# A change to a kernel

A Trainium2 kernel in raw Bass. Each change is traced through the code before it is run; then its result is given, and at the end why.

## The inputs

From the reference program:

~~~python
kernel_name = 'mk_audio_tower_d1_tok_audfeat512_r4_4b8731'
~~~

The reference program's inputs, by name, type and shape:

~~~text
x: float32 [32, 375, 128]
L0_tok_W: float32 [128, 128]
L0_tok_b: float32 [128]
L0_attn_Wu: float32 [384, 128]
L0_attn_bu: float32 [384]
L0_attn_Wv: float32 [384, 128]
L0_attn_bv: float32 [384]
L0_attn_Wo: float32 [128, 384]
L0_attn_bo: float32 [128]
L0_attn_Wp: float32 [128, 1]
L0_attn_bp: float32 [128]
L0_attn_Wl: float32 [3, 128, 128]
L0_attn_bl: float32 [3, 128]
L0_attn_Wr: float32 [384, 128]
L0_attn_br: float32 [384]
L0_ffn_Wg: float32 [128, 8]
L0_ffn_bg: float32 [8]
L0_ffn_W1: float32 [8, 128, 512]
L0_ffn_b1: float32 [8, 512]
L0_ffn_W2: float32 [8, 512, 128]
L0_ffn_b2: float32 [8, 128]
~~~

## The kernel

This version passes the check below. Parts that the changes do not touch are left out, as marked.

~~~python
from contextlib import ExitStack
import concourse.bass as bass
from concourse import mybir
F32 = mybir.dt.float32
F32R = mybir.dt.float32r
I32 = mybir.dt.int32
U32 = mybir.dt.uint32
ALU = mybir.AluOpType
ACT = mybir.ActivationFunctionType
P = 128
B, L, D = 32, 375, 128
K = 128
LO = L - K + 1
HALF = LO // 2
NB = 2
TOK = NB * LO
T = B // NB
PAIRS = T // 2
CH = 384
MC = CH // P
NE, FF = 8, 512
FC = FF // P
GROUPS = TOK // HALF
LN_EPS = 1e-5
SKEW = LO + HALF
LAGS = 512
Q = 64
QG = 4
GR = CH // QG
IT, GI = NE, GR // NE
M_TOK, M_L0, M_R, M_UVG, M_O, M_END = 0, 128, 512, 896, 1672, 2056
UVG = 2 * CH + NE
# ... lines 33 to 39 stand in the diff
    comb_dram = nc.dram_tensor("comb_dram", [2, NE * GROUPS, HALF], F32).ap()
    with ExitStack() as ctx:
        def sem(name):
            return ctx.enter_context(nc.semaphore(name))
        def in_sbuf(stack):
            return lambda name, shape, dt=F32: stack.enter_context(nc.sbuf_tensor(name, shape, dt))
        bank = [ctx.enter_context(nc.psum_tensor(f"bank{i}", [P, 512], F32)) for i in range(8)]
        sb = in_sbuf(ctx)
        mat_sb = sb("mat_sb", [P, M_END])
        col_sb = sb("col_sb", [P, C_END])
        row_sb = sb("row_sb", [1, UVG])
        centre = sb("centre", [P, P])
        mean_mat = sb("mean_mat", [P, P])
# ... lines 53 to 58 stand in the diff
        lag_stack = ExitStack()
        lb = in_sbuf(lag_stack)
        idx_i = lb("idx_i", [P, LAGS], I32)
# ... lines 62 to 68 stand in the diff
        featT = lb("featT", [P, B])
        coef = lb("coef", [P, 3, B])
# ... lines 71 to 76 stand in the diff
        early = ExitStack()
        eb = in_sbuf(early)
        V = eb("V", [HALF, 2, CH, B])
        first = ExitStack()
        fb = in_sbuf(first)
# ... lines 82 to 103 stand in the diff
        skew = [hb(f"skew{r}", [P, QG, Q + Q + SKEW]) for r in range(TR)]
        ot = [hb(f"ot{q}", [P, 4, LO]) for q in range(3)]
        vst = [hb(f"vst{q}", [HALF, 2, 16, B]) for q in range(3)]
        w1_raw = hb("w1_raw", [P, FF])
        b1_raw = hb("b1_raw", [1, FF])
        third.close()
        early.close()
        w2_hi = sb("w2_hi", [P, NE, FF], F32R)
        w2_lo = sb("w2_lo", [P, NE, FF], F32R)
        uu = [sb(f"uu{s}", [P, MC, TOK]) for s in range(2)]
        oo = [sb(f"oo{s}", [P, MC, TOK]) for s in range(2)]
# ... lines 115 to 123 left out
        lg = sb("lg", [HALF, GROUPS, NE])
        top = sb("top", [HALF, GROUPS, 8])
        topi = sb("topi", [HALF, GROUPS, 8], U32)
        topf = sb("topf", [HALF, GROUPS, 8])
        turn = sb("turn", [P, 1])
        gap = sb("gap", [HALF, GROUPS])
        ed = sb("ed", [HALF, GROUPS])
        es = sb("es", [HALF, GROUPS])
        pr = sb("pr", [HALF, 2, GROUPS])
        oh = sb("oh", [HALF, 2, GROUPS, NE])
        comb = sb("comb", [HALF, NE, GROUPS])
        cT = sb("cT", [NE * GROUPS, HALF])
        cb = [sb(f"cb{s}", [P, NE, TOK]) for s in range(2)]
        staging = ExitStack()
        w2_raw = [in_sbuf(staging)(f"w2_raw{k}", [P, FF]) for k in range(2)]
        staging.close()
# ... lines 140 to 142 left out
        scaled = [sb(f"scaled{r}", [P, TOK]) for r in range(2)]
        acc = [sb(f"acc{s}", [P, TOK]) for s in range(2)]
        mats_in, cols_in, feat_in = sem("mats_in"), sem("cols_in"), sem("feat_in")
        consts = sem("consts")
        iota_done = sem("iota_done")
# ... lines 148 to 153 stand in the diff
        conv_steps, conv_done = sem("conv_steps"), sem("conv_done")
        h_done, xc_done, sq_done, var_done = sem("h_done"), sem("xc_done"), sem("sq_done"), sem("var_done")
        ln_done, y0_done, ys_done = sem("ln_done"), sem("y0_done"), sem("ys_done")
# ... lines 157 to 163 stand in the diff
        v_staged = sem("v_staged")
        toep_mm, toep_out, skew_ready = sem("toep_mm"), sem("toep_out"), sem("skew_ready")
        o_stored = [sem(f"o_stored{q}") for q in range(3)]
        w1_in, w1_mm, w1_hi_done, w1_lo_done = (sem(n) for n in ("w1_in", "w1_mm", "w1_hi_done", "w1_lo_done"))
        w2_in = [sem(f"w2_in{k}") for k in range(2)]
        w2_hi_done, w2_lo_done = sem("w2_hi_done"), sem("w2_lo_done")
        uoh_in = [sem(f"uoh_in{s}") for s in range(2)]
        y_done, att_done, h2_done = sem("y_done"), sem("att_done"), sem("h2_done")
        xc2, sq2_done, var2, ln2, y0s, yss = (sem(n) for n in ("xc2", "sq2_done", "var2", "ln2", "y0s", "yss"))
        nt2_done, w2s, xn2_done, hi2, lo2 = (sem(n) for n in ("nt2_done", "w2s", "xn2_done", "hi2", "lo2"))
        gate_mm, gate_steps, gap_exp, comb_done, combT, cT_done = (
            sem(n) for n in ("gate_mm", "gate_steps", "gap_exp", "comb_done", "combT", "cT_done"))
        comb_stored = [sem(f"comb_stored{s}") for s in range(2)]
        cb_in = [sem(f"cb_in{s}") for s in range(2)]
# ... lines 178 to 184 stand in the diff
            return col_sb[:, c:c + 1]
        block = ctx.enter_context(nc.Block())
# ... lines 187 to 193 stand in the diff
            sp.dma_start(mat_sb[:], mats).then_inc(mats_in, 16)
            sp.dma_start(col_sb[:], cols).then_inc(cols_in, 16)
            sp.dma_start(row_sb[:], rows).then_inc(cols_in, 16)
# ... lines 197 to 236 stand in the diff
                dst = skew[r][0:Q, :, Q:Q + width] if r % 2 == 0 else skew[r][Q:P, :, 0:width]
                src = bass.AP(lag_dram.tensor, lag_dram.offset + QG * g * LAGS, [[1, Q], [LAGS, QG], [1, width]])
                sp.dma_start(dst, src).then_inc(skew_in[r], 16)
            def load_w1(e):
                sp.dma_start(w1_raw[:], w1[:, bass.ds(e, 1)].rearrange("p a n -> p (a n)")).then_inc(w1_in, 16)
                sp.dma_start(b1_raw[:], b1[bass.ds(e, 1), :]).then_inc(w1_in, 16)
# ... lines 243 to 249 stand in the diff
            def toeplitz(i, more):
                for q in range(3):
                    for r in range(TR):
                        if more or q < 2:
                            g = GI * i + 4 * q + r
                            sp.wait_ge(toep_mm, g + 1)
                            load_skew(g + TR, r)
                    sp.wait_ge(toep_out, EV_CR + GI * i + 4 * q + 4)
                    sp.dma_start(o_groups[bass.ds(3 * i + q, 1)].rearrange("a p q l -> (a p) q l"), ot[q][:]
                                 ).then_inc(o_stored[q], 16)
                if more:
                    sp.wait_ge(w1_mm, i + 1)
                    load_w1(i + 1)
            with sp.Fori(0, IT - 1) as i:
# ... lines 264 to 267 left out
            for q in range(3):
                sp.wait_ge(o_stored[q], DMA_CR + 16 * IT)
            def load_uoh(t, s):
                sp.dma_start(uu[s][:], u_dram[bass.ds(t, 1)].rearrange("a p m n -> (a p) m n")).then_inc(uoh_in[s], 16)
                for c in range(MC):
                    sp.dma_start(oo[s][:, c].rearrange("p (b l) -> p b l", b=NB),
                                 o_dram[P * c:P * c + P, bass.ds(NB * t, NB), :]).then_inc(uoh_in[s], 16)
                sp.dma_start(hh[s][:], h_dram[bass.ds(t, 1)].rearrange("a p n -> (a p) n")).then_inc(uoh_in[s], 16)
            def spread_comb(t, s, i):
# ... lines 277 to 281 left out
                flat = bass.AP(comb_dram.tensor, comb_dram.offset + s * NE * TOK, [[0, P], [1, NE * TOK]])
# ... lines 283 to 289 left out
            def tiles(i, prep_last, load):
                for s in range(2):
# ... lines 292 to 299 left out
                    sp.dma_start(out[:, bass.ds(t, 1), :].rearrange("p a n -> p (a n)"), acc[s][:]
                                 ).then_inc(out_stored[s], 16)
            tiles(0, True, True)
            with sp.Fori(1, PAIRS - 1) as i:
                tiles(i, True, True)
            tiles(PAIRS - 1, False, False)
            for s in range(2):
# ... lines 307 to 324 stand in the diff
                        pool.wait_ge(toep_mm, GI * i + 4 * q + 4 - GI)
                    pool.tensor_copy(vst[q][:], V[:, :, bass.ds(48 * i + 16 * q, 16), :]).then_inc(v_staged, 1)
            stage_v(0, True)
            with pool.Fori(1, IT) as i:
                stage_v(i, False)
            def gated(t, s, i):
                pool.wait_ge(uoh_in[s], 80 * (i + 1))
                pool.tensor_tensor(uu[s][:], uu[s][:], oo[s][:], ALU.mult).then_inc(y_done, 1)
            def experts(t, s, i, more, first):
                for e in range(NE):
# ... lines 335 to 342 left out
                    pool.tensor_tensor(acc[s][:], src[:], scaled[e % 2][:], ALU.add).then_inc(added, 1)
                    if e == 4 and more:
# ... lines 345 to 349 left out
            with pool.Fori(1, PAIRS - 1) as i:
                for s in range(2):
                    experts(2 * i + s, s, i, True, False)
            for s in range(2):
                experts(T - 2 + s, s, PAIRS - 1, False, False)
        @block.tensor
        def _(pe):
            def split_product(ps, w_hi_, w_lo_, a_hi, a_lo, start, stop):
# ... lines 358 to 421 stand in the diff
                        pe.wait_ge(w1_in, 32 * i + 32)
                        pe.wait_ge(w1_lo_done, i + W_CR)
                        pe.matmul(bank[4][:], centre[:], w1_raw[:], start=True, stop=False)
                        pe.matmul(bank[4][:], row_mean[:], b1_raw[:], start=False, stop=True).then_inc(w1_mm, 1)
                    pe.wait_ge(skew_ready, GI * i + r + 1)
# ... lines 427 to 429 left out
                    ps = bank[r % 4]
                    for k in range(2):
                        for c in range(QG):
                            mm = pe.matmul(ps[32 * c:32 * c + 32, 0:LO],
                                           vst[r // 4][:, k, QG * (r % 4) + c, :],
                                           skew[r % TR][0:HALF, c, Q + HALF * k:Q + HALF * k + LO],
                                           start=k == 0, stop=k == 1, skip_group_check=True)
                    mm.then_inc(toep_mm, 1)
            with pe.Fori(0, IT) as i:
                toeplitz(i)
            pe.wait_ge(toep_out, EV_CR + GR)
            pe.wait_ge(w1_lo_done, W_CR + NE)
            UP, DOWN, ATT, XC = bank[0:4], bank[4:6], bank[6], bank[7]
            def prep_att(t, s):
                pe.wait_ge(y_done, t + 1)
                if not (isinstance(t, int) and t < 1):
# ... lines 446 to 449 left out
            def prep_xc(t, s):
# ... lines 451 to 453 left out
                pe.matmul(XC[:, 0:TOK], centre[:], h2[s][:], start=True, stop=True).then_inc(xc2, 1)
            def prep_var(t):
                pe.wait_ge(sq2_done, t + 1)
                pe.matmul(ATT[:, 0:TOK], mean_mat[:], sq2[:], start=True, stop=True).then_inc(var2, 1)
            def prep_gate(t, s):
# ... lines 459 to 461 left out
                for q in range(GROUPS):
                    th = hl3[s][:, 0, HALF * q:HALF * q + HALF]
                    tl = hl3[s][:, 1, HALF * q:HALF * q + HALF]
                    ps = ATT[0:HALF, NE * q:NE * q + NE]
# ... lines 466 to 469 left out
            def prep_turn(t):
                pe.wait_ge(comb_done, t + 1)
                pe.transpose(ATT[0:NE * GROUPS, 64:64 + HALF], comb[:].rearrange("p e g -> p (e g)"),
                             ident[0:HALF, 0:HALF]).then_inc(combT, 1)
# ... lines 474 to 516 left out
            with pe.Fori(1, PAIRS - 1) as i:
                for s in range(2):
                    tile(2 * i + s, s)
            tile(T - 2, 0)
            tile(T - 1, 1, prep=False)
            for k in range(NE * FC - LAG, NE * FC):
# ... lines 523 to 594 stand in the diff
                        act.wait_ge(o_stored[r // 4], 16 * i + DMA_CR)
                    act.wait_ge(toep_mm, GI * i + r + 1)
                    act.activation(ot[r // 4][:, r % 4, ::-1], bank[r % 4][:, 0:LO], ACT.Copy).then_inc(toep_out, 1)
                    if r == GI // 2:
                        act.wait_ge(w1_mm, i + 1)
                        act.activation(w1_hi[:, bass.ds(i, 1)].rearrange("p a n -> p (a n)"), bank[4][:], ACT.Copy
                                       ).then_inc(w1_hi_done, 1)
            with act.Fori(0, IT) as i:
                toeplitz(i)
            for e in range(NE):
                act.wait_ge(w2_in[e % 2], 16 * (e // 2) + 16)
                act.activation(w2_hi[:, e], w2_raw[e % 2][:], ACT.Copy).then_inc(w2_hi_done, 1)
            ATT, XC = bank[6], bank[7]
            def prep_sq(t):
                act.wait_ge(xc2, t + 1)
                act.activation(sq2[:], XC[:, 0:TOK], ACT.Square).then_inc(sq2_done, 1)
            def prep_rstd(t):
                act.wait_ge(var2, t + 1)
                act.activation(lnv2[:], ATT[:, 0:TOK], ACT.Ln, bias=eps_col[:]).then_inc(ln2, 1)
                act.wait_ge(ln2, t + 1)
                if not (isinstance(t, int) and t < 1):
                    act.wait_ge(xn2_done, t)
                act.activation(y02[:], lnv2[:], ACT.Exp, scale=-0.5).then_inc(y0s, 1)
                act.wait_ge(y0s, t + 1)
                act.activation(ys2[:], y02[:], ACT.Square).then_inc(yss, 1)
            def prep_hi(t, s):
                act.wait_ge(xn2_done, t + 1)
                if not (isinstance(t, int) and t < 2):
                    act.wait_ge(up_mm, NE * FC * (t - 1))
                act.activation(hl3[s][:, 0], xn2[:], ACT.Copy, bias=1.0).then_inc(hi2, 1)
# ... lines 625 to 627 left out
            def tile(t, s, prep):
                for k in range(NE * FC):
# ... lines 630 to 635 left out
                            prep_hi(t + 1, 1 - s)
                        if k == 23:
                            prep_exp(t + 1)
                    j = NE * FC * t + k
                    act.wait_ge(up_mm, j + 1)
# ... lines 641 to 646 stand in the diff
            prep_exp(0)
            tile(0, 0, True)
            tile(1, 1, True)
            with act.Fori(1, PAIRS - 1) as i:
                for s in range(2):
                    tile(2 * i + s, s, True)
            tile(T - 2, 0, True)
            tile(T - 1, 1, False)
        @block.vector
        def _(dve):
            dve.sem_inc(xn_done, XN_CR)
            dve.sem_inc(w1_lo_done, W_CR)
            dve.memset(eps_col[:], LN_EPS)
            dve.wait_ge(cols_in, 32)
            dve.tensor_scalar(tok_bias[:], col(C_TOKB), 0.1, -3.0, ALU.mult, ALU.add).then_inc(coef_steps, 1)
            dve.wait_ge(iota_done, 2)
            dve.tensor_copy(idx_f[:], idx_i[:]).then_inc(iota_done, 1)
# ... lines 664 to 670 left out
            dve.wait_ge(tau_done, 1)
            tau = coef[:, 0]
            step(dve.tensor_tensor(pw[:, 1], tau, tau, ALU.mult))
            step(dve.tensor_scalar(den[:, 0], tau, 1.0, None, ALU.add))
            for j in range(1, 7):
                step(dve.scalar_tensor_tensor(den[:, j], pw[:, j], 1.0, den[:, j - 1], ALU.add, ALU.mult))
                step(dve.tensor_tensor(pw[:, j + 1], pw[:, j], pw[:, j], ALU.mult))
            step(dve.tensor_scalar(coef[:, 1], pw[:, 7], -1.0, None, ALU.mult))
            step(dve.reciprocal(coef[:, 2], den[:, 6]))
# ... lines 680 to 693 stand in the diff
                    t = 2 * i + s
                    dve.wait_ge(x_in[s], 16 * i + 16)
                    dve.wait_ge(h_done, 2 * t + 2)
                    dve.tensor_copy(tn[s][:], coef[:, :, bass.ds(NB * t, NB)]).then_inc(conv_steps, 1)
                    for b in range(NB):
                        if b == 0:
                            dve.wait_ge(conv_steps, 5 * t + 1)
                        dve.scalar_tensor_tensor(ee[s][:, b], xt[s][:, b, 0:LO - 1], tn[s][:, 1, b:b + 1],
                                                 xt[s][:, b, K:L], ALU.mult, ALU.add).then_inc(conv_steps, 1)
                        dve.tensor_tensor_scan(sc[s][:, b, 0:K], tn[s][:, 0, b:b + 1].to_broadcast([P, K]),
                                               xt[s][:, b, 0:K], 0.0, ALU.mult, ALU.add).then_inc(conv_steps, 1)
                    for b in range(NB):
                        dve.wait_ge(conv_steps, 5 * t + 3 + 2 * b)
# ... lines 707 to 734 stand in the diff
                    dve.wait_ge(skew_in[r % TR], 16 * (3 * i + r // TR) + 16)
                    if r % 2 == 0:
                        ins = dve.tensor_copy(b[Q:P, :, Q:Q + SKEW], b[0:Q, :, 2 * Q:2 * Q + SKEW])
                    else:
                        ins = dve.tensor_copy(b[0:Q, :, Q:Q + SKEW], b[Q:P, :, 0:SKEW])
                    ins.then_inc(skew_ready, 1)
                    if r == GI // 2 + 2:
                        dve.wait_ge(w1_hi_done, i + 1)
                        w = bass.ds(i, 1)
                        dve.tensor_tensor(w1_lo[:, w].rearrange("p a n -> p (a n)"), bank[4][:],
                                          w1_hi[:, w].rearrange("p a n -> p (a n)").bitcast(F32), ALU.subtract
                                          ).then_inc(w1_lo_done, 1)
            with dve.Fori(0, IT) as i:
# ... lines 748 to 752 left out
            ATT, XC = bank[6], bank[7]
            def prep_h2(t, s, i):
                dve.wait_ge(att_done, t + 1)
                dve.wait_ge(uoh_in[s], 80 * (i + 1))
                if not (isinstance(t, int) and t < 2):
                    dve.wait_ge(added, NE * (t - 2) + 1)
                dve.scalar_tensor_tensor(h2[s][:], ATT[:, 0:TOK], col(C_BO), hh[s][:], ALU.add, ALU.add
                                         ).then_inc(h2_done, 1)
            def prep_nt(t):
                dve.wait_ge(yss, t + 1)
                dve.scalar_tensor_tensor(nt2[:], ATT[:, 0:TOK], LN_EPS, ys2[:], ALU.add, ALU.mult).then_inc(nt2_done, 1)
            def prep_w(t):
                dve.wait_ge(nt2_done, t + 1)
                dve.scalar_tensor_tensor(nt2[:], nt2[:], -3.0, y02[:], ALU.add, ALU.mult).then_inc(w2s, 1)
            def prep_xn(t):
# ... lines 768 to 770 left out
                dve.scalar_tensor_tensor(xn2[:], XC[:, 0:TOK], -0.5, nt2[:], ALU.mult, ALU.mult).then_inc(xn2_done, 1)
# ... lines 772 to 776 left out
            route_steps, top_steps = sem("route_steps"), sem("top_steps")
# ... lines 778 to 785 left out
            def prep_index(t):
                dve.wait_ge(top_steps, 8 * t + GROUPS)
# ... lines 788 to 791 left out
            def prep_comb(t):
# ... lines 793 to 798 left out
                dve.tensor_scalar(es[:], ed[:], 1.0, None, ALU.add).then_inc(route_steps, 1)
# ... lines 800 to 802 left out
                dve.tensor_tensor(pr[:, 1], ed[:], pr[:, 0], ALU.mult).then_inc(route_steps, 1)
                for j in range(2):
                    dve.tensor_tensor(oh[:, j], iota_e[0:HALF], bc(topf[:, :, j]), ALU.is_equal).then_inc(route_steps, 1)
                dve.wait_ge(route_steps, S * t + 6)
                for j in range(2):
                    dve.tensor_tensor(oh[:, j], oh[:, j], bc(pr[:, j]), ALU.mult).then_inc(route_steps, 1)
# ... lines 809 to 811 left out
                dve.tensor_tensor(comb[:].rearrange("p e g -> p g e"), oh[:, 0], oh[:, 1], ALU.add).then_inc(comb_done, 1)
            def prep_turn(t):
                dve.wait_ge(combT, t + 1)
                dve.tensor_copy(cT[:], ATT[0:NE * GROUPS, 64:64 + HALF]).then_inc(cT_done, 1)
            def scale(t, e, s, i):
# ... lines 817 to 820 left out
                dve.scalar_tensor_tensor(scaled[e % 2][:], bank[4 + e % 2][:, 0:TOK], col(C_B2 + e), cb[s][:, e],
                                         ALU.add, ALU.mult).then_inc(scaled_done, 1)
# ... lines 823 to 909 left out
~~~

## The check

Each version is built for the chip and then run in the instruction-level simulator with its race detector on. The run must end, and the outputs must be finite and agree with the reference within bounds. A version can fail by a data race, a semaphore race, a deadlock, NaN or inf, wrong values, a read of memory that it has not written, or a refusal by the build. The simulator fills memory that was never written with NaN and refuses most reads of bytes that still belong to an earlier tile.

## Change 1, to the kernel above

~~~diff
--- before.py
+++ after.py
@@ -33,7 +33,6 @@
 C_TOKB, C_WP, C_BP, C_BL, C_BR, C_BO, C_B2, C_END = 0, 1, 2, 3, 6, 9, 10, 18
 def build(nc, x, feat, mats, cols, rows, b1, w1, w2, out):
     h_dram = nc.dram_tensor("h_dram", [T, P, TOK], F32).ap()
-    xn_dram = nc.dram_tensor("xn_dram", [T, P, 2, TOK], F32).ap()
     u_dram = nc.dram_tensor("u_dram", [T, P, MC, TOK], F32).ap()
     lag_dram = nc.dram_tensor("lag_dram", [CH, LAGS], F32).ap()
     o_dram = nc.dram_tensor("o_dram", [CH, B, LO], F32).ap()
@@ -53,6 +52,7 @@
         ident = sb("ident", [P, P])
         row_mean = sb("row_mean", [1, P])
         eps_col = sb("eps_col", [P, 1])
+        one_col = sb("one_col", [P, 1])
         iota_e = sb("iota_e", [P, GROUPS, NE])
         uvg_hi = sb("uvg_hi", [P, UVG], F32R)
         uvg_lo = sb("uvg_lo", [P, UVG], F32R)
@@ -62,7 +62,10 @@
         idx_f = lb("idx_f", [P, LAGS])
         r_h = lb("r_h", [P, LAGS])
         r_sq = lb("r_sq", [P, LAGS])
+        r_ms = lb("r_ms", [P, LAGS])
         r_rms = lb("r_rms", [P, LAGS])
+        w_layer = lb("w_layer", [P, P])
+        b_layer = lb("b_layer", [P, 1])
         r_inv = lb("r_inv", [P, LAGS])
         r_g = lb("r_g", [P, LAGS])
         lag_sb = lb("lag_sb", [P, MC, LAGS])
@@ -71,6 +74,7 @@
         pw = lb("pw", [P, 8, B])
         den = lb("den", [P, 7, B])
         tok_bias = lb("tok_bias", [P, 1])
+        ee = [lb(f"ee{s}", [P, NB, LO - 1]) for s in range(2)]
         lag_stack.close()
         w1_hi = sb("w1_hi", [P, NE, FF], F32R)
         w1_lo = sb("w1_lo", [P, NE, FF], F32R)
@@ -82,22 +86,15 @@
         iota_i = fb("iota_i", [P, GROUPS, NE], I32)
         xt = [fb(f"xt{s}", [P, NB, L]) for s in range(2)]
         tn = [fb(f"tn{s}", [P, 3, NB]) for s in range(2)]
-        ee = [fb(f"ee{s}", [P, NB, LO - 1]) for s in range(2)]
         sc = [fb(f"sc{s}", [P, NB, L]) for s in range(2)]
         ht = [fb(f"ht{s}", [P, TOK]) for s in range(2)]
         sq1 = [fb(f"sq1{s}", [P, TOK]) for s in range(2)]
         lnv1 = [fb(f"lnv1{s}", [P, TOK]) for s in range(2)]
         y01 = [fb(f"y01{s}", [P, TOK]) for s in range(2)]
-        ys1 = [fb(f"ys1{s}", [P, TOK]) for s in range(2)]
-        nt1 = [fb(f"nt1{s}", [P, TOK]) for s in range(2)]
         xn1 = [fb(f"xn1{s}", [P, TOK]) for s in range(2)]
-        hl1 = [fb(f"hl1{s}", [P, 2, TOK], F32R) for s in range(2)]
+        hl1 = [[fb(f"hl1{par}{s}", [P, 2, TOK], F32R) for s in range(2)] for par in range(2)]
+        ut = [fb(f"ut{s}", [P, MC, TOK]) for s in range(2)]
         first.close()
-        second = ExitStack()
-        gb = in_sbuf(second)
-        hl2 = [gb(f"hl2{s}", [P, 2, TOK], F32R) for s in range(2)]
-        ut = [gb(f"ut{s}", [P, MC, TOK]) for s in range(2)]
-        second.close()
         third = ExitStack()
         hb = in_sbuf(third)
         TR = 4
@@ -148,6 +145,7 @@
         z_done, tau_done, coef_steps = sem("z_done"), sem("tau_done"), sem("coef_steps")
         fold_mm, fold_hi, fold_lo = sem("fold_mm"), sem("fold_hi"), sem("fold_lo")
         lag_h, lag_sq, lag_ms, lag_rms = sem("lag_h"), sem("lag_sq"), sem("lag_ms"), sem("lag_rms")
+        lag_copied, lag_staged, lag_r = sem("lag_copied"), sem("lag_staged"), sem("lag_r")
         lag_add, lag_inv, lag_g, lag_mm = sem("lag_add"), sem("lag_inv"), sem("lag_g"), sem("lag_mm")
         lag_out, lag_stored = sem("lag_out"), sem("lag_stored")
         x_in = [sem(f"x_in{s}") for s in range(2)]
@@ -157,7 +155,6 @@
         nt_done, w_done, xn_done = sem("nt_done"), sem("w_done"), sem("xn_done")
         hi_done, lo_done = sem("hi_done"), sem("lo_done")
         stored1 = [sem(f"stored1{s}") for s in range(2)]
-        xn_in = [sem(f"xn_in{s}") for s in range(2)]
         uv_mm, uv_act = sem("uv_mm"), sem("uv_act")
         u_stored = [sem(f"u_stored{s}") for s in range(2)]
         skew_in = [sem(f"skew_in{r}") for r in range(TR)]
@@ -178,7 +175,7 @@
         up_mm, hid_h, hid_l, down_mm = sem("up_mm"), sem("hid_h"), sem("hid_l"), sem("down_mm")
         scaled_done, added = sem("scaled_done"), sem("added")
         out_stored = [sem(f"out_stored{s}") for s in range(2)]
-        H_CR, XN_CR, UV_CR, EV_CR, W_CR, ST_CR, DMA_CR = 4, 2, 7, 4, 1, 32, 16
+        H_CR, XN_CR, XC_CR, UV_CR, UM_CR, EV_CR, W_CR, DMA_CR = 4, 2, 2, 4, 14, 4, 1, 16
         def m(a, n):
             return mat_sb[:, a:a + n]
         def col(c):
@@ -187,7 +184,7 @@
         @block.sync
         def _(sp):
             for s in range(2):
-                sp.sem_inc(stored1[s], ST_CR)
+                sp.sem_inc(stored1[s], DMA_CR)
                 sp.sem_inc(u_stored[s], DMA_CR)
             for q in range(3):
                 sp.sem_inc(o_stored[q], DMA_CR)
@@ -197,40 +194,20 @@
             sp.dma_start(featT[:], feat).then_inc(feat_in, 16)
             for s in range(2):
                 sp.dma_start(xt[s][:], x[:, NB * s:NB * s + NB, :]).then_inc(x_in[s], 16)
+            def store_h(g):
+                for s in range(2):
+                    t = 2 * g + s
+                    sp.wait_ge(h_done, H_CR + 2 * t + 2)
+                    sp.dma_start(h_dram[bass.ds(t, 1)].rearrange("a p n -> (a p) n"), ht[s][:]).then_inc(stored1[s], 16)
+            with sp.Fori(0, PAIRS - 1) as g:
+                for s in range(2):
+                    t = 2 * g + s
+                    sp.wait_ge(conv_done, 2 * t + 2)
+                    sp.dma_start(xt[s][:], x[:, bass.ds(NB * (t + 2), NB), :]).then_inc(x_in[s], 16)
+                store_h(g)
+            store_h(PAIRS - 1)
             sp.wait_ge(lag_out, MC)
             sp.dma_start(lag_dram.rearrange("(m p) n -> p m n", p=P), lag_sb[:]).then_inc(lag_stored, 16)
-            def tokens(i, more):
-                for s in range(2):
-                    t = 2 * i + s
-                    if more:
-                        sp.wait_ge(conv_done, 2 * t + 2)
-                        sp.dma_start(xt[s][:], x[:, bass.ds(NB * (t + 2), NB), :]).then_inc(x_in[s], 16)
-                for s in range(2):
-                    t = 2 * i + s
-                    sp.wait_ge(h_done, H_CR + 2 * t + 2)
-                    sp.dma_start(h_dram[bass.ds(t, 1)].rearrange("a p n -> (a p) n"), ht[s][:]).then_inc(stored1[s], 16)
-                    sp.wait_ge(hi_done, t + 1)
-                    sp.wait_ge(lo_done, t + 1)
-                    sp.dma_start(xn_dram[bass.ds(t, 1)].rearrange("a p k n -> (a p) k n"), hl1[s][:].bitcast(F32)).then_inc(stored1[s], 16)
-            with sp.Fori(0, PAIRS - 1) as i:
-                tokens(i, True)
-            tokens(PAIRS - 1, False)
-            for s in range(2):
-                sp.wait_ge(stored1[s], ST_CR + 32 * PAIRS)
-            for s in range(2):
-                sp.dma_start(hl2[s][:].bitcast(F32), xn_dram[s]).then_inc(xn_in[s], 16)
-            def project(i, more):
-                for s in range(2):
-                    t = 2 * i + s
-                    sp.wait_ge(uv_act, UV_CR + 7 * t + 3)
-                    sp.dma_start(u_dram[bass.ds(t, 1)].rearrange("a p m n -> (a p) m n"), ut[s][:]).then_inc(u_stored[s], 16)
-                    if more:
-                        sp.wait_ge(uv_mm, 7 * t + 7)
-                        sp.dma_start(hl2[s][:].bitcast(F32), xn_dram[bass.ds(t + 2, 1)].rearrange("a p k n -> (a p) k n")
-                                     ).then_inc(xn_in[s], 16)
-            with sp.Fori(0, PAIRS - 1) as i:
-                project(i, True)
-            project(PAIRS - 1, False)
             sp.wait_ge(lag_stored, 16)
             def load_skew(g, r):
                 width = SKEW + Q
@@ -243,7 +220,8 @@
             o_groups = o_dram.rearrange("(n q c) b l -> n (c b) q l", q=4, c=QG)
             for s in range(2):
                 sp.wait_ge(u_stored[s], DMA_CR + 16 * PAIRS)
-            sp.wait_ge(uv_mm, 7 * T)
+                sp.wait_ge(stored1[s], DMA_CR + 16 * PAIRS)
+            sp.wait_ge(uv_mm, UM_CR + 7 * T)
             for r in range(TR):
                 load_skew(r, r)
             load_w1(0)
@@ -307,18 +285,59 @@
                 sp.wait_ge(out_stored[s], 16 * PAIRS)
         @block.gpsimd
         def _(pool):
+            pool.sem_inc(h_done, H_CR)
             pool.memset(mean_mat[:], 1.0 / D).then_inc(consts, 1)
             pool.memset(row_mean[:], 1.0 / D).then_inc(consts, 1)
             pool.memset(centre[:], -1.0 / D).then_inc(consts, 1)
             pool.memset(ident[:], 0.0).then_inc(consts, 1)
-            pool.wait_ge(consts, 4)
+            pool.memset(one_col[:], 1.0).then_inc(consts, 1)
+            pool.wait_ge(consts, 5)
             pool.affine_select(out=centre[:], in_=centre[:], compare_op=ALU.not_equal, fill=1.0 - 1.0 / D,
                                base=0, pattern=[[-1, P]], channel_multiplier=1).then_inc(consts, 1)
             pool.affine_select(out=ident[:], in_=ident[:], compare_op=ALU.not_equal, fill=1.0,
                                base=0, pattern=[[-1, P]], channel_multiplier=1).then_inc(consts, 1)
             pool.iota(idx_i[:], pattern=[[-1, LAGS]], base=LO - 1, channel_multiplier=0).then_inc(iota_done, 1)
             pool.iota(iota_i[:], pattern=[[0, GROUPS], [1, NE]], base=0, channel_multiplier=0).then_inc(iota_done, 1)
+            def scale_h(g):
+                for s in range(2):
+                    t = 2 * g + s
+                    pool.wait_ge(conv_done, 2 * t + 2)
+                    pool.wait_ge(stored1[s], 16 * g + DMA_CR)
+                    pool.wait_ge(xc_done, t + 1)
+                    pool.tensor_tensor(ht[s][:].rearrange("p (b l) -> p b l", b=NB), sc[s][:, :, K - 1:L],
+                                       tn[s][:, 2].unsqueeze(2).to_broadcast([P, NB, LO]), ALU.mult
+                                       ).then_inc(h_done, 2)
+            def stage_layer(l):
+                pool.wait_ge(lag_h, l + 1)
+                pool.tensor_copy(w_layer[:], mat_sb[:, bass.ds(P * l + M_L0, P)]).then_inc(lag_staged, 1)
+                pool.tensor_copy(b_layer[:], col_sb[:, bass.ds(l + C_BL, 1)]).then_inc(lag_staged, 1)
+            def pair(g, par, ahead=True):
+                for s in range(2):
+                    t = 2 * g + s
+                    pool.wait_ge(y0_done, t + 1)
+                    pool.tensor_tensor(sq1[s][:], y01[s][:], y01[s][:], ALU.mult).then_inc(ys_done, 1)
+                if ahead:
+                    scale_h(g + 1)
+                for s in range(2):
+                    t = 2 * g + s
+                    pool.wait_ge(xn_done, XN_CR + t + 1)
+                    if not isinstance(g, int) or g > 0:
+                        pool.wait_ge(uv_mm, 14 * g)
+                    pool.tensor_tensor(hl1[par][s][:, 0], xn1[s][:], one_col[:].to_broadcast([P, TOK]), ALU.add
+                                       ).then_inc(hi_done, 1)
+            pool.wait_ge(mats_in, 16)
+            pool.wait_ge(cols_in, 32)
+            scale_h(0)
+            pair(0, 0)
+            with pool.Fori(0, 3) as j:
+                stage_layer(j)
+                pair(2 * j + 1, 1)
+                pair(2 * j + 2, 0)
+            pair(PAIRS - 1, 1, False)
             pool.wait_ge(uv_act, UV_CR + 7 * T)
+            for s in range(2):
+                pool.wait_ge(u_stored[s], DMA_CR + 16 * PAIRS)
+                pool.wait_ge(stored1[s], DMA_CR + 16 * PAIRS)
             def stage_v(i, first):
                 for q in range(3):
                     if not first:
@@ -358,64 +377,91 @@
                 pe.matmul(ps, w_hi_, a_hi, start=start, stop=False)
                 pe.matmul(ps, w_hi_, a_lo, start=False, stop=False)
                 return pe.matmul(ps, w_lo_, a_hi, start=False, stop=stop)
+            pe.sem_inc(xc_done, XC_CR)
+            pe.sem_inc(uv_mm, UM_CR)
+            XC1, VAR1, UV = bank[0:2], bank[2:4], bank[4:8]
+            NET = VAR1[1]
             pe.wait_ge(mats_in, 16)
             pe.wait_ge(feat_in, 16)
-            pe.matmul(bank[0][:, 0:B], m(M_TOK, P), featT[:], start=True, stop=True).then_inc(z_done, 1)
-            pe.wait_ge(consts, 6)
+            pe.matmul(UV[2][:, 0:B], m(M_TOK, P), featT[:], start=True, stop=True).then_inc(z_done, 1)
+            pe.wait_ge(consts, 7)
             pe.wait_ge(cols_in, 32)
             HU = UVG // 2
             for k in range(2):
-                pe.matmul(bank[1 + k][:, 0:HU], centre[:], m(M_UVG + k * HU, HU), start=True, stop=False)
-                pe.matmul(bank[1 + k][:, 0:HU], row_mean[:], row_sb[:, k * HU:(k + 1) * HU],
+                pe.matmul(UV[k][:, 0:HU], centre[:], m(M_UVG + k * HU, HU), start=True, stop=False)
+                pe.matmul(UV[k][:, 0:HU], row_mean[:], row_sb[:, k * HU:(k + 1) * HU],
                           start=False, stop=True).then_inc(fold_mm, 1)
-            for layer in range(4):
-                pe.wait_ge(lag_sq, layer + 1)
-                pe.matmul(bank[3][:, 0:LAGS], mean_mat[:], r_sq[:], start=True, stop=True).then_inc(lag_ms, 1)
-                pe.wait_ge(lag_g, layer + 1)
-                if layer < 3:
-                    pe.matmul(bank[4][:, 0:LAGS], m(M_L0 + P * layer, P), r_g[:], start=True, stop=True
-                              ).then_inc(lag_mm, 1)
-                else:
-                    for c in range(MC):
-                        pe.matmul(bank[5 + c][:, 0:LAGS], m(M_R + P * c, P), r_g[:], start=True, stop=True
-                                  ).then_inc(lag_mm, 1)
-            def norm1(i):
-                for s in range(2):
-                    t = 2 * i + s
+            def net_ms(l):
+                pe.wait_ge(lag_sq, l + 1)
+                pe.matmul(NET[:, 0:LAGS], mean_mat[:], r_sq[:], start=True, stop=True).then_inc(lag_ms, 1)
+            def net_layer(l, g):
+                pe.wait_ge(lag_g, l + 1)
+                pe.wait_ge(lag_staged, 2 * l + 2)
+                pe.wait_ge(nt_done, 2 * g + 2)
+                pe.matmul(NET[:, 0:LAGS], w_layer[:], r_g[:], start=True, stop=True).then_inc(lag_mm, 1)
+            def net_last():
+                pe.wait_ge(lag_g, 4)
+                pe.wait_ge(xn_done, XN_CR + T)
+                for c in range(MC):
+                    pe.matmul(bank[c][:, 0:LAGS], m(M_R + P * c, P), r_g[:], start=True, stop=True).then_inc(lag_r, 1)
+            def centred(g):
+                for s in range(2):
+                    t = 2 * g + s
                     pe.wait_ge(h_done, H_CR + 2 * t + 2)
                     pe.wait_ge(xn_done, t + 1)
-                    pe.matmul(bank[s][:, 0:TOK], centre[:], ht[s][:], start=True, stop=True).then_inc(xc_done, 1)
-                for s in range(2):
-                    t = 2 * i + s
+                    pe.matmul(XC1[s][:, 0:TOK], centre[:], ht[s][:], start=True, stop=True).then_inc(xc_done, 1)
+            def variance(g, copied):
+                for s in range(2):
+                    t = 2 * g + s
                     pe.wait_ge(sq_done, t + 1)
-                    pe.matmul(bank[2 + s][:, 0:TOK], mean_mat[:], sq1[s][:], start=True, stop=True
+                    if s == 1 and copied is not None:
+                        pe.wait_ge(lag_copied, copied)
+                    pe.matmul(VAR1[s][:, 0:TOK], mean_mat[:], sq1[s][:], start=True, stop=True
                               ).then_inc(var_done, 1)
+            def project(g, par, ahead=True, net=None, last=False):
+                for k in range(14):
+                    if ahead and k == 8:
+                        centred(g + 2)
+                    if ahead and k == 12:
+                        variance(g + 2, None if net is None else net + 2)
+                    if net is not None and k == 3:
+                        net_layer(net, g + 1)
+                    if net is not None and k == 7:
+                        net_ms(net + 1)
+                    if last and k == 2:
+                        net_last()
+                    s, c = k // 7, k % 7
+                    t = 2 * g + s
+                    hi, lo = hl1[par][s][:, 0], hl1[par][s][:, 1]
+                    if c == 0:
+                        pe.wait_ge(hi_done, t + 1)
+                        pe.wait_ge(lo_done, t + 1)
+                    pe.wait_ge(uv_act, 7 * t + c + 1)
+                    ps = UV[(14 * par + k) % 4]
+                    if c < MC:
+                        split_product(ps[:, 0:TOK], uvg_hi[:, P * c:P * c + P], uvg_lo[:, P * c:P * c + P],
+                                      hi, lo, True, True).then_inc(uv_mm, 1)
+                    else:
+                        q = c - MC
+                        th, tl = hi[:, HALF * q:HALF * q + HALF], lo[:, HALF * q:HALF * q + HALF]
+                        pe.matmul(ps[0:HALF, 0:CH], th, uvg_hi[:, CH:2 * CH], start=True, stop=False)
+                        pe.matmul(ps[0:HALF, 0:CH], th, uvg_lo[:, CH:2 * CH], start=False, stop=False)
+                        pe.matmul(ps[0:HALF, 0:CH], tl, uvg_hi[:, CH:2 * CH], start=False, stop=True
+                                  ).then_inc(uv_mm, 1)
+            net_ms(0)
+            centred(0)
+            variance(0, 1)
+            centred(1)
+            variance(1, None)
             pe.wait_ge(tau_done, 1)
             pe.wait_ge(fold_lo, 2)
-            pe.wait_ge(lag_rms, 4)
-            with pe.Fori(0, PAIRS) as i:
-                norm1(i)
-            pe.wait_ge(xn_done, XN_CR + T)
+            with pe.Fori(0, 3) as j:
+                project(2 * j, 0)
+                project(2 * j + 1, 1, net=j)
+            project(PAIRS - 2, 0, ahead=False)
+            project(PAIRS - 1, 1, ahead=False, last=True)
+            pe.wait_ge(uv_act, UV_CR + 7 * T)
             pe.wait_ge(lag_out, MC)
-            def project(i):
-                for s in range(2):
-                    t = 2 * i + s
-                    pe.wait_ge(xn_in[s], 16 * i + 16)
-                    hi, lo = hl2[s][:, 0], hl2[s][:, 1]
-                    for c in range(MC):
-                        pe.wait_ge(uv_act, 7 * t + c + 1)
-                        split_product(bank[c][:, 0:TOK], uvg_hi[:, P * c:P * c + P], uvg_lo[:, P * c:P * c + P],
-                                      hi, lo, True, True).then_inc(uv_mm, 1)
-                    for q in range(GROUPS):
-                        pe.wait_ge(uv_act, 7 * t + 4 + q)
-                        ps = bank[3 + q][0:HALF, 0:CH]
-                        th, tl = hi[:, HALF * q:HALF * q + HALF], lo[:, HALF * q:HALF * q + HALF]
-                        pe.matmul(ps, th, uvg_hi[:, CH:2 * CH], start=True, stop=False)
-                        pe.matmul(ps, th, uvg_lo[:, CH:2 * CH], start=False, stop=False)
-                        pe.matmul(ps, tl, uvg_hi[:, CH:2 * CH], start=False, stop=True).then_inc(uv_mm, 1)
-            with pe.Fori(0, PAIRS) as i:
-                project(i)
-            pe.wait_ge(uv_act, UV_CR + 7 * T)
             def toeplitz(i):
                 for r in range(GI):
                     if r == GI // 2:
@@ -523,72 +569,80 @@
                 down(T - 1, k)
         @block.scalar
         def _(act):
-            act.sem_inc(h_done, H_CR)
             act.sem_inc(uv_act, UV_CR)
             act.sem_inc(toep_out, EV_CR)
             act.wait_ge(cols_in, 32)
             act.wait_ge(z_done, 1)
             act.wait_ge(coef_steps, 1)
-            act.activation(coef[:, 0], bank[0][:, 0:B], ACT.Sigmoid, bias=tok_bias[:], scale=0.1).then_inc(tau_done, 1)
+            UV, NET = bank[4:8], bank[3]
+            act.activation(coef[:, 0], UV[2][:, 0:B], ACT.Sigmoid, bias=tok_bias[:], scale=0.1).then_inc(tau_done, 1)
             HU = UVG // 2
+            act.wait_ge(iota_done, 3)
+            act.activation(r_h[:], idx_f[:], ACT.Identity, bias=col(C_BP), scale=col(C_WP)).then_inc(lag_h, 1)
+            act.wait_ge(lag_h, 1)
+            act.activation(r_sq[:], r_h[:], ACT.Square).then_inc(lag_sq, 1)
             for k in range(2):
                 act.wait_ge(fold_mm, k + 1)
-                act.activation(uvg_hi[:, k * HU:(k + 1) * HU], bank[1 + k][:, 0:HU], ACT.Copy).then_inc(fold_hi, 1)
-            act.wait_ge(iota_done, 3)
-            act.activation(r_h[:], idx_f[:], ACT.Identity, bias=col(C_BP), scale=col(C_WP)).then_inc(lag_h, 1)
-            for layer in range(4):
-                act.wait_ge(lag_h, layer + 1)
-                act.activation(r_sq[:], r_h[:], ACT.Square).then_inc(lag_sq, 1)
-                act.wait_ge(lag_ms, layer + 1)
-                act.activation(r_rms[:], bank[3][:, 0:LAGS], ACT.Sqrt).then_inc(lag_rms, 1)
-                if layer < 3:
-                    act.wait_ge(lag_mm, layer + 1)
-                    act.activation(r_h[:], bank[4][:, 0:LAGS], ACT.Identity, bias=col(C_BL + layer)).then_inc(lag_h, 1)
-                else:
-                    for c in range(MC):
-                        act.wait_ge(lag_mm, 4 + c)
-                        act.activation(lag_sb[:, c], bank[5 + c][:, 0:LAGS], ACT.Identity, bias=col(C_BR + c)
-                                       ).then_inc(lag_out, 1)
-            def norm1(i):
-                for s in range(2):
-                    t = 2 * i + s
-                    act.wait_ge(conv_done, 2 * t + 2)
-                    act.wait_ge(stored1[s], 32 * i + ST_CR)
-                    for b in range(NB):
-                        act.activation(ht[s][:, LO * b:LO * b + LO], sc[s][:, b, K - 1:L], ACT.Copy,
-                                       scale=tn[s][:, 2, b:b + 1]).then_inc(h_done, 1)
-                for s in range(2):
-                    t = 2 * i + s
-                    act.wait_ge(xc_done, t + 1)
-                    act.activation(sq1[s][:], bank[s][:, 0:TOK], ACT.Square).then_inc(sq_done, 1)
-                for s in range(2):
-                    t = 2 * i + s
+                act.activation(uvg_hi[:, k * HU:(k + 1) * HU], UV[k][:, 0:HU], ACT.Copy).then_inc(fold_hi, 1)
+            def square(g, s):
+                t = 2 * g + s
+                act.wait_ge(xc_done, XC_CR + t + 1)
+                act.activation(sq1[s][:], bank[s][:, 0:TOK], ACT.Square).then_inc(sq_done, 1)
+            def rstd(g, rms=None):
+                act.preload_act_table_set("natural_log_exp_and_others")
+                for s in range(2):
+                    t = 2 * g + s
                     act.wait_ge(var_done, t + 1)
                     act.wait_ge(xn_done, t + 1)
                     act.activation(lnv1[s][:], bank[2 + s][:, 0:TOK], ACT.Ln, bias=eps_col[:]).then_inc(ln_done, 1)
                     act.wait_ge(ln_done, t + 1)
                     act.activation(y01[s][:], lnv1[s][:], ACT.Exp, scale=-0.5).then_inc(y0_done, 1)
-                    act.wait_ge(y0_done, t + 1)
-                    act.activation(ys1[s][:], y01[s][:], ACT.Square).then_inc(ys_done, 1)
-                for s in range(2):
-                    t = 2 * i + s
-                    act.wait_ge(xn_done, XN_CR + t + 1)
-                    act.activation(hl1[s][:, 0], xn1[s][:], ACT.Copy, bias=1.0).then_inc(hi_done, 1)
-            with act.Fori(0, PAIRS) as i:
-                norm1(i)
-            def project(i):
-                for s in range(2):
-                    t = 2 * i + s
-                    act.wait_ge(u_stored[s], 16 * i + DMA_CR)
-                    for c in range(MC):
-                        act.wait_ge(uv_mm, 7 * t + c + 1)
-                        act.activation(ut[s][:, c], bank[c][:, 0:TOK], ACT.Silu).then_inc(uv_act, 1)
-                    for q in range(GROUPS):
-                        act.wait_ge(uv_mm, 7 * t + 4 + q)
+                if rms is not None:
+                    act.wait_ge(lag_copied, rms + 1)
+                    act.activation(r_rms[:], r_ms[:], ACT.Sqrt).then_inc(lag_rms, 1)
+            def project(g, par, ahead=True, net=None, last=False):
+                for k in range(14):
+                    if ahead and k in (9, 10):
+                        square(g + 2, k - 9)
+                    if net is not None and k == 4:
+                        act.wait_ge(lag_mm, net + 1)
+                        act.activation(r_h[:], NET[:, 0:LAGS], ACT.Identity, bias=b_layer[:]).then_inc(lag_h, 1)
+                        act.wait_ge(lag_h, net + 2)
+                        act.activation(r_sq[:], r_h[:], ACT.Square).then_inc(lag_sq, 1)
+                    if last and k == 4:
+                        for c in range(MC):
+                            act.wait_ge(lag_r, c + 1)
+                            act.activation(lag_sb[:, c], bank[c][:, 0:LAGS], ACT.Identity, bias=col(C_BR + c)
+                                           ).then_inc(lag_out, 1)
+                    s, c = k // 7, k % 7
+                    t = 2 * g + s
+                    ps = UV[(14 * par + k) % 4]
+                    if c == 0:
+                        act.wait_ge(u_stored[s], 16 * g + DMA_CR)
+                    act.wait_ge(uv_mm, UM_CR + 7 * t + c + 1)
+                    if c < MC:
+                        act.activation(ut[s][:, c], ps[:, 0:TOK], ACT.Silu).then_inc(uv_act, 1)
+                    else:
+                        q = c - MC
                         act.activation(V[:, q % 2, :, bass.ds(NB * t + q // 2, 1)].rearrange("p c a -> p (c a)"),
-                                       bank[3 + q][0:HALF, 0:CH], ACT.Silu).then_inc(uv_act, 1)
-            with act.Fori(0, PAIRS) as i:
-                project(i)
+                                       ps[0:HALF, 0:CH], ACT.Silu).then_inc(uv_act, 1)
+                    if c == MC:
+                        act.wait_ge(uv_act, UV_CR + 7 * t + MC)
+                        act.dma_start(u_dram[bass.ds(t, 1)].rearrange("a p m n -> (a p) m n"), ut[s][:]
+                                      ).then_inc(u_stored[s], 16)
+            for s in range(2):
+                square(0, s)
+            rstd(0)
+            for s in range(2):
+                square(1, s)
+            with act.Fori(0, 3) as j:
+                rstd(2 * j + 1, j)
+                project(2 * j, 0)
+                rstd(2 * j + 2)
+                project(2 * j + 1, 1, net=j)
+            rstd(PAIRS - 1, 3)
+            project(PAIRS - 2, 0, ahead=False)
+            project(PAIRS - 1, 1, ahead=False, last=True)
             def toeplitz(i):
                 for r in range(GI):
                     if r % 4 == 0:
@@ -641,6 +695,7 @@
                     if not (isinstance(t, int) and t == 0 and k < NR):
                         act.wait_ge(down_mm, j - NR + 1)
                     act.activation(hid_hi[k % NR][:], bank[k % 4][:, 0:TOK], ACT.Relu).then_inc(hid_h, 1)
+            act.preload_act_table_set("natural_log_exp_and_others")
             prep_sq(0)
             prep_rstd(0)
             prep_hi(0, 0)
@@ -680,14 +735,17 @@
             HU = UVG // 2
             for k in range(2):
                 dve.wait_ge(fold_hi, k + 1)
-                dve.tensor_tensor(uvg_lo[:, k * HU:(k + 1) * HU], bank[1 + k][:, 0:HU],
+                dve.tensor_tensor(uvg_lo[:, k * HU:(k + 1) * HU], bank[4 + k][:, 0:HU],
                                   uvg_hi[:, k * HU:(k + 1) * HU].bitcast(F32), ALU.subtract).then_inc(fold_lo, 1)
-            for layer in range(4):
-                dve.wait_ge(lag_rms, layer + 1)
+            def net_copy(l):
+                dve.wait_ge(lag_ms, l + 1)
+                dve.tensor_copy(r_ms[:], bank[3][:, 0:LAGS]).then_inc(lag_copied, 1)
+            def net_norm(l):
+                dve.wait_ge(lag_rms, l + 1)
                 dve.tensor_scalar(r_rms[:], r_rms[:], 1e-8, None, ALU.add).then_inc(lag_add, 1)
-                dve.wait_ge(lag_add, layer + 1)
+                dve.wait_ge(lag_add, l + 1)
                 dve.reciprocal(r_inv[:], r_rms[:]).then_inc(lag_inv, 1)
-                dve.wait_ge(lag_inv, layer + 1)
+                dve.wait_ge(lag_inv, l + 1)
                 dve.scalar_tensor_tensor(r_g[:], r_h[:], 0.0, r_inv[:], ALU.max, ALU.mult).then_inc(lag_g, 1)
             def conv(i):
                 for s in range(2):
@@ -707,28 +765,38 @@
                         dve.tensor_tensor_scan(sc[s][:, b, K:L], tn[s][:, 0, b:b + 1].to_broadcast([P, LO - 1]),
                                                ee[s][:, b], sc[s][:, b, K - 1:K], ALU.mult, ALU.add
                                                ).then_inc(conv_done, 1)
-            def norm1(i):
-                for s in range(2):
-                    t = 2 * i + s
+            def norm1(g, par):
+                for s in range(2):
+                    t = 2 * g + s
                     dve.wait_ge(ys_done, t + 1)
-                    dve.scalar_tensor_tensor(nt1[s][:], bank[2 + s][:, 0:TOK], LN_EPS, ys1[s][:], ALU.add, ALU.mult
+                    dve.scalar_tensor_tensor(sq1[s][:], bank[2 + s][:, 0:TOK], LN_EPS, sq1[s][:], ALU.add, ALU.mult
                                              ).then_inc(nt_done, 1)
+                for s in range(2):
+                    t = 2 * g + s
                     dve.wait_ge(nt_done, t + 1)
-                    dve.scalar_tensor_tensor(lnv1[s][:], nt1[s][:], -3.0, y01[s][:], ALU.add, ALU.mult
+                    dve.scalar_tensor_tensor(lnv1[s][:], sq1[s][:], -3.0, y01[s][:], ALU.add, ALU.mult
                                              ).then_inc(w_done, 1)
                     dve.wait_ge(w_done, t + 1)
                     dve.scalar_tensor_tensor(xn1[s][:], bank[s][:, 0:TOK], -0.5, lnv1[s][:], ALU.mult, ALU.mult
                                              ).then_inc(xn_done, 1)
                 for s in range(2):
-                    t = 2 * i + s
+                    t = 2 * g + s
                     dve.wait_ge(hi_done, t + 1)
-                    dve.scalar_tensor_tensor(hl1[s][:, 1], xn1[s][:], 1.0, hl1[s][:, 0].bitcast(F32),
+                    dve.scalar_tensor_tensor(hl1[par][s][:, 1], xn1[s][:], 1.0, hl1[par][s][:, 0].bitcast(F32),
                                              ALU.add, ALU.subtract).then_inc(lo_done, 1)
             conv(0)
-            with dve.Fori(1, PAIRS) as i:
-                conv(i)
-                norm1(i - 1)
-            norm1(PAIRS - 1)
+            net_copy(0)
+            conv(1)
+            norm1(0, 0)
+            with dve.Fori(0, 3) as j:
+                conv(2 * j + 2)
+                norm1(2 * j + 1, 1)
+                net_norm(j)
+                conv(2 * j + 3)
+                norm1(2 * j + 2, 0)
+                net_copy(j + 1)
+            norm1(PAIRS - 1, 1)
+            net_norm(3)
             def toeplitz(i):
                 for r in range(GI):
                     b = skew[r % TR]
~~~

### Trace

1. Hunks in order. `xn_dram` is deleted. `one_col` is added. `r_ms`, `w_layer`, `b_layer` and the moved `ee` join the lag stack. `first` loses `ys1`/`nt1`, doubles `hl1` by parity and takes `ut`; `second` is deleted. New semaphores are `lag_copied`, `lag_staged`, `lag_r`; `xn_in` goes. Credits become `XC_CR` 2, `UM_CR` 14, `UV_CR` 4, with `DMA_CR` for `stored1`. SP only loads `xt` and stores `ht`. Pool takes h scaling, the y0 square, the hi half and layer staging. PE interleaves `project(g)` with `centred(g+2)`/`variance(g+2)` and the lag net (bank 3). ACT and DVE follow, and ACT issues the `u_dram` store.

2. Sizes: T=16, PAIRS=8, LO=248, TOK=496, 7 products per tile. Does `first` outgrow the space? `first`: iota 128 + xt 6000 + tn 48 + sc 6000 + five TOK pairs 19840 + hl1 15872 + ut 11904 = 59792 bytes. `third` printed: skew 32000 + ot 11904 + vst 12288 + w1_raw 2048 + b1_raw 2048 = 60288. `third` still covers it. The lag stack is about 29.5 KiB, under the 32 KiB of `w1_hi` and `w1_lo`. Persistent growth is one column.

3. Does the aliasing hold? `skew` covers xt through most of xn1; SP first waits `uv_mm, UM_CR + 7 * T`, which needs every hi and lo, plus both `stored1`. `vst` covers the end of hl1 and `ut`; pool waits `uv_act, UV_CR + 7 * T` and both `u_stored`. `w1_raw` lies over `ut[1]`, loaded after SP's `u_stored` wait. `w1_hi`/`w1_lo` lie over the lag buffers: SP waits `lag_stored` before `load_w1`, and the chain w1_in, w1_mm, w1_hi_done follows.

4. Tile credits. PE writes XC1[s] after `xn_done, t + 1`: 2+(t−2)+1, so tile t−2 is normalised. `ht` is rewritten after `stored1 >= 16g+16` and `xc_done >= t+1`, meaning the t−2 store and matmul are over. DVE's `h_done, 2 * t + 2` equals 4+2(t−2)+2, freeing sc, tn and ee. Pool's one `then_inc(h_done, 2)` per tile replaces two increments, so the counts agree. The Trainium skill's overview states compute semaphores step by 1; whether a step of 2 is refused is not shown, and nothing printed refuses it.

5. `sq1` now has three roles. ACT squares into it after xc_done t, itself after xn of t−2, which comes after the last user. Pool overwrites after `y0_done`, which is after `var_done`, so PE has read it. DVE's in-place `sq1` follows `ys_done`; its reread waits `nt_done`. `lnv1` and `y01` are rewritten after `xn_done, t + 1`. No stale read remains there.

6. `hl1[par]`: pair g waits `uv_mm, 14 * g` = 14+14(g−2)+14, the end of pair g−2. g=1 needs 14 (the credit), g=2 needs 28, g=7 needs 98. DVE's lo half follows hi_done, and PE waits for both halves.

7. UV banks: product n=14g+k uses bank 4+n%4; `(14 * par + k) % 4` agrees since 28%4=0. `uv_act, 7 * t + c + 1` with credit 4 is the evacuation of n−4. For the first uses, z sits in bank 6 and the fold in 4 and 5; PE waits `tau_done` and `fold_lo, 2`, and DVE's operand moved to `bank[4 + k]` to match. ACT's reader uses 14+n+1, so the reserve is cancelled exactly.

8. Bank 3 is shared by VAR1[1] and NET. Can variance overwrite the net? `variance(0, 1)` waits for copy 0. At j=0: variance(2) in project(0) at k=12; `net_layer(0, 2)` in project(1) at k=3 waits `nt_done >= 6`, so both tiles of pair 2 have been read. ACT reads NET, then lag_sq lets `net_ms(1)` overwrite; DVE copies; `variance(3, 2)` waits lag_copied 2. Middle j=1: nt_done 10, lag_copied 3, variance(5). Last j=2: nt_done 14, lag_copied 4, variance(7). Every pair of accesses, reads by two engines included, is ordered by semaphores.

9. Net buffers. `r_ms` is recopied after net_norm waited `lag_rms`. `r_rms` is rewritten after lag_copied(l), which follows lag_mm and hence lag_g. `w_layer` is replaced after `lag_h, l + 1`, after the prior lag_mm and the ACT bias read. `b_layer` is read after lag_mm, which PE gave only after `lag_staged, 2 * l + 2`. Slices 128·l+128 and column 3+l for l=0..2 match the old weights and biases.

10. Does the prologue hang? ACT issues r_h and r_sq before the fold; net_ms(0) runs; DVE reaches net_copy(0) after conv(0); variance(0) gets lag_copied 1. rstd(0), pool's squares, then scale_h(1), which needs conv(1), placed before norm1(0). xn(0) releases pool's hi(0) and PE's centred(1). SP loads pair g+1 after conv(g) and stores h(g), matching DVE's demand.

11. Loop j=0. ACT rstd(1,0) precedes project(0). PE k=8 centred(2) needs scale_h(2) and xn of pair 1: DVE conv(2), norm1(1); pool pair(1). None needs ACT's project. ACT squares before k=9 and 10; PE's variance at k=12 needs them, and its k=9 to 11 need evacuations 5 to 7. Then rstd(2). PE k=3 in project(1) needs lag_g 1 and nt of pair 2: DVE net_norm(0), conv(3), norm1(2), whose ys comes after ACT's rstd(2). ACT's lag_mm wait is before its k=4, with k=0..3 already produced. hi(2) needs uv_mm 28, project(0) over. net_copy(1) meets net_ms(1) at PE k=7. Could pool's stage_layer(1), waiting lag_h 2, block it? That comes at ACT's k=4, needing of the layer staging only lag_staged 2. There is no cycle; j=1 repeats it.

12. The tail: conv(7) and norm1(6) fall in j=2, rstd(7,3) needs lag_copied 4, hi(7) needs 98 after project(5). net_norm(3) gives lag_g 4; `net_last` at k=2 waits xn_done 18, so banks 0..2 are free; ACT reads them before its k=4. SP gets lag_out 3. PE waits uv_act 116 and lag_out before toeplitz reuses banks.

13. Operands. Pool touches only SBUF in the new code, its broadcasts are of written columns (`one_col` is under consts 5), and the fp32r halves are written at that dtype. PE's consts wait is 7, matching 5+2. ACT's store is an HWDGE DMA issued after `uv_act, UV_CR + 7 * t + MC`, so completion rather than issue gates it; only one DMA per `u_stored[s]` is in flight. The first u_stored wait of 16 can only be met by SP's credit. `h_dram` is reread after SP's full `stored1` wait.

14. Values: y01·y01 replaces Square; xn+1 on pool replaces Copy with bias 1.0. The formulas are otherwise unchanged.

15. Weighing: no fault has been met. The riskiest new access is the lag net in bank 3 between variances, closed by `pe.wait_ge(nt_done, 2 * g + 2)` and `pe.wait_ge(lag_copied, copied)`. The remaining doubt is a builder rule on `then_inc(h_done, 2)` or the table preload, which no printed line settles. The forecast is a pass.

Verdict before the run: it passes the check (chance of passing: 80 in 100).

### Result

The version passed the check.

## Why change 1 passed

A near version failed with a data race:

~~~text
RaceCondition: Single-core race (core 0)
WRITE(vst0) without proper synchronization with prior op READ(ut0) that updates u_stored0 to 144, but this WRITE only waited on u_stored0 >= 128. The prior op is SDMA packets on HWDGE queue of Activation (qActDynamicHW) engines 0,1,2,3,4,5,6,7,8,9,10,11,12,13,14,15 (#14 on engine 0).
Prior Instruction I-3915 : ACT DMACopy wait:S[uv_act]>=105 out=[dt.float32@u_dram_set+2666496:[[1488, 128], [1, 1488]]] in=[dt.float32@ut0_set:[[1488, 128], [1, 1488]]] queue=qActDynamicHW mode=Copy oob_is_err=True cce_op=AluOpType.bypass single_packet=False ant_dge_precooked=True  update:S[u_stored0]+=16
[cut]
~~~

From that version to this one:

~~~diff
--- before.py
+++ after.py
@@ -336,4 +336,7 @@
             pair(PAIRS - 1, 1, False)
             pool.wait_ge(uv_act, UV_CR + 7 * T)
+            for s in range(2):
+                pool.wait_ge(u_stored[s], DMA_CR + 16 * PAIRS)
+                pool.wait_ge(stored1[s], DMA_CR + 16 * PAIRS)
             def stage_v(i, first):
                 for q in range(3):
~~~

The change moves `ut` from the deleted `second` stack to the end of `first`, under `third`. By declared sizes, `ut[0]` occupies about bytes 47888 to 53840 of that region and `vst[0]` 43904 to 48000, so they overlap. In the kernel before, `ut` began 7936 bytes in and lay wholly under `skew`, so the sync queue's `u_stored` wait before `load_skew` protected it.

Pool now writes `vst` over the source of a DMA that ACT issues. `pool.wait_ge(uv_act, UV_CR + 7 * T)` proves that the evacuations are complete, but not the last stores. The near version stopped there. Its message names the pair: ACT's store reading `ut0`, with `wait:S[uv_act]>=105` (4 + 7·14 + 3, so tile 14), raises `u_stored0` to 144, while the `vst0` write is covered only to 128. The 128 is likely ACT's own `act.wait_ge(u_stored[s], 16 * g + DMA_CR)` at g = 7, carried through `uv_act`.

The added `pool.wait_ge(u_stored[s], DMA_CR + 16 * PAIRS)` asks for 16 + 128 = 144, the last store's full count. The deciding rule is from the DMA skill page: only the full completion count says a transfer is finished. The message applies it to the read side.

On a chip. No chip run of this version is shown, and a pass in the simulator leaves that open.

The trace in hindsight. The forecast was right. Step 3 decided it: it found `vst` over `ut` and quoted both `uv_act` and the two `u_stored` waits. Step 13 adds that completion, not issue, gates the store.

Step 2 is false in one number: "The lag stack is about 29.5 KiB". The declared sizes add up to 29432 bytes, 28.7 KiB, still under the 32 KiB of `w1_hi` and `w1_lo`.

Step 15 ranked bank 3 as the riskiest access; the near run failed at the `ut`/`vst` reuse instead. The pass settles, for the build and simulator, the open doubts over `then_inc(h_done, 2)` and the table preload. No step rested on a left-out line.

To carry over. When a buffer that is the source of a DMA moves under memory reused later, check that each engine's first write there is ordered after that DMA, for instance by a wait for its full completion count, its own or one carried through another engine, and not only after the compute that filled the buffer.
